# A change to a kernel

A Trainium2 kernel in Tile. Each change is traced through the code before it is run; then its result is given, and at the end why.

## The inputs

From the reference program:

~~~python
kernel_name = 'mk_conv_preact_d2_conv_nchw512_53fb84'
~~~

The reference program's inputs, by name, type and shape:

~~~text
x: float32 [8, 512, 64, 64]
L0_conv_w_q: float32 [512, 512]
L0_conv_w_off1: float32 [64]
L0_conv_b_off1: float32 [64]
L0_conv_w_off2: float32 [2, 64]
L0_conv_w_kv: float32 [1024, 512]
L0_conv_w_out: float32 [512, 512]
L0_conv_b_out: float32 [512]
L1_conv_conv_w: float32 [32, 512]
L1_conv_conv_b: float32 [32]
L1_conv_dw_w: float32 [32, 1, 3, 3]
L1_conv_dw_b: float32 [32]
L1_conv_fc1_w: float32 [256, 1024]
L1_conv_fc1_b: float32 [256]
L1_conv_fc2_w: float32 [1024, 256]
L1_conv_fc2_b: float32 [1024]
L1_conv_de_w: float32 [32, 1, 3, 3]
L1_conv_de_b: float32 [32]
L1_conv_out_w: float32 [512, 32]
L1_conv_out_b: float32 [512]
~~~

## The kernel

This version passes the check below.

~~~python
from contextlib import ExitStack
import concourse.bass as bass
import concourse.tile as tile
from concourse import mybir
from concourse._compat import with_exitstack
from concourse.masks import make_identity
F32 = mybir.dt.float32
I32 = mybir.dt.int32
AF = mybir.ActivationFunctionType
ALU = mybir.AluOpType
AX = mybir.AxisListType
PSUM = bass.MemoryType.PSUM
DRAM = bass.MemoryType.DRAM
P = 128
B = 8
C = 512
NCC = C // P
HW = 64
N = HW * HW
TP = 512
NT = N // TP
NQ = TP // P
HEADS = 8
DH = 64
NK = 256
SCALE = 0.125
OFF_SCALE = 4.0
CB = 32
ROWS = 16
NB = NK + 32
EPS = 1e-5
V_WOFF1, V_BOFF1, V_BOUT, V_CONVB = 0, 1, 2, 6
V_DWW, V_DWB, V_DEW, V_DEB, V_OUTB, V_FC1B, V_OFF2 = 7, 16, 17, 26, 27, 31, 33
V_N = 37
K_GRP, K_BASE, K_GRPNO = 0, 128, 160
K_N = 176
LOGIT_MAX = 60.0
@with_exitstack
def kernel_body(
    ctx: ExitStack,
    tc: tile.TileContext,
    x: bass.AP,
    w_qT: bass.AP,
    w_kvT: bass.AP,
    w_outT: bass.AP,
    conv_wT: bass.AP,
    fc1_wT: bass.AP,
    fc2_wT: bass.AP,
    fc2_bias: bass.AP,
    out_wT: bass.AP,
    vecs: bass.AP,
    consts: bass.AP,
    out: bass.AP,
):
    nc = tc.nc
    xs = x.rearrange("b (cc p) n -> b p cc n", p=P)
    outs = out.rearrange("b (cc p) n -> b p cc n", p=P)
    cpool = ctx.enter_context(tc.tile_pool(name="cpool", bufs=1))
    esp = ctx.enter_context(tc.tile_pool(name="esp", bufs=4))
    t2 = ctx.enter_context(tc.tile_pool(name="t2", bufs=2))
    gp = ctx.enter_context(tc.tile_pool(name="gp", bufs=2))
    small = ctx.enter_context(tc.tile_pool(name="small", bufs=1))
    ps_s = ctx.enter_context(tc.tile_pool(name="ps_s", bufs=2, space=PSUM))
    ps_a = ctx.enter_context(tc.tile_pool(name="ps_a", bufs=1, space=PSUM))
    ps_mm = ctx.enter_context(tc.tile_pool(name="ps_mm", bufs=2, space=PSUM))
    dpool = ctx.enter_context(tc.tile_pool(name="dpool", bufs=2, space=DRAM))
    regions = [cpool.tile([P, NCC, N], F32, name=f"image{j}") for j in range(2)]
    spares = [cpool.tile([P, NCC, TP], F32, name=f"spare{j}") for j in range(2)]
    wbuf = cpool.tile([P, NCC, TP], F32, name="wbuf")
    wflat = wbuf.rearrange("p a n -> p (a n)")
    wout = cpool.tile([P, NCC, C], F32, name="wout")
    kt = cpool.tile([P, NCC, NK], F32, name="kt")
    vt = cpool.tile([P, 2, C], F32, name="vt")
    convw = cpool.tile([P, NCC, CB], F32, name="convw")
    outw = cpool.tile([P, C], F32, name="outw")
    fc2b = cpool.tile([P, NB], F32, name="fc2b")
    place = {b: b for b in range(B)}
    region = {b: b % 2 for b in range(B)}
    def spot(b, k):
        j = region[b]
        k %= NT + 1
        return spares[j] if k == NT else regions[j][:, :, k * TP : (k + 1) * TP]
    def x_tile(b, t):
        return spot(b, t + 1)
    def q_tile(b, t):
        return spot(b, t)
    def out_tile(b, t):
        return spot(b, t - 1)
    ident = cpool.tile([P, P], F32, name="ident")
    make_identity(nc, ident)
    cst = cpool.tile([P, K_N], F32, name="cst")
    nc.sync.dma_start(cst, consts)
    vec = cpool.tile([P, V_N], F32, name="vec")
    nc.sync.dma_start(vec, vecs)
    nhalf = cpool.tile([P, NCC], F32, name="nhalf")
    nc.vector.memset(nhalf, -0.5)
    sel = cpool.tile([P, NCC, DH], F32, name="sel")
    nc.vector.memset(sel, 0.0)
    for hp in range(NCC):
        nc.vector.memset(sel[:, hp, hp::NCC], 1.0)
    fold = cpool.tile([P, CB], F32, name="fold")
    nc.vector.tensor_add(fold, ident[:, 0:CB], ident[:, CB : 2 * CB])
    for j in range(2, 4):
        nc.vector.tensor_add(fold, fold, ident[:, j * CB : (j + 1) * CB])
    bounds = cpool.tile([P, B, NCC], F32, name="bounds")
    def load_wq():
        nc.sync.dma_start(wbuf, w_qT.rearrange("(cc p) o -> p cc o", p=P))
    def load_wkv(part):
        wv = w_kvT.rearrange("(cc p) o -> p cc o", p=P)
        nc.sync.dma_start(wbuf, wv[:, :, part * C : (part + 1) * C])
    def load_weights_late():
        nc.sync.dma_start(wout, w_outT.rearrange("(cc p) o -> p cc o", p=P))
        nc.sync.dma_start(convw, conv_wT.rearrange("(cc p) o -> p cc o", p=P))
        nc.sync.dma_start(outw, out_wT)
        nc.sync.dma_start(fc2b, fc2_bias)
    def col(k, n=1):
        return vec[:, k : k + n]
    def drain(*gens):
        for gen in gens:
            for _ in gen:
                pass
    def new_stats(which, b):
        return small.tile([P, NCC, NT, 6], F32, tag=f"st{which}", name=f"st{which}_{b}")
    def group_stats(st, which, b):
        nm = f"{which}_{b}"
        mv = small.tile([P, NCC, 2], F32, tag="mv", name=f"mv{nm}")
        for cc in range(NCC):
            nc.vector.bn_aggr(mv[:, cc, :], st[:, cc].rearrange("p t s -> p (t s)"))
        mean, var = mv[:, :, 0], mv[:, :, 1]
        yield None
        gps = ps_mm.tile([P, TP], F32, tag="mm", name=f"gps{nm}")
        nc.tensor.matmul(gps[:, :NCC], cst[:, K_GRP : K_GRP + P], mean, start=True, stop=True)
        gs = small.tile([P, 2, NCC], F32, tag=f"gs{which}", name=f"gs{nm}")
        nc.vector.tensor_copy(gs[:, 0], gps[:, :NCC])
        dv = small.tile([P, NCC], F32, tag="dv", name=f"dv{nm}")
        nc.vector.tensor_sub(dv, mean, gs[:, 0])
        nc.vector.tensor_mul(dv, dv, dv)
        nc.vector.tensor_add(dv, dv, var)
        yield None
        gps2 = ps_mm.tile([P, TP], F32, tag="mm", name=f"gpsb{nm}")
        nc.tensor.matmul(gps2[:, :NCC], cst[:, K_GRP : K_GRP + P], dv, start=True, stop=True)
        ve = small.tile([P, NCC], F32, tag="ve", name=f"ve{nm}")
        nc.vector.tensor_scalar_add(ve, gps2[:, :NCC], EPS)
        nc.gpsimd.tensor_tensor(gs[:, 1], ve, nhalf, ALU.pow)
        yield None
        return gs
    both_pools = ((t2, "t2"), (gp, "g"))
    def load_x(b, order=range(NT)):
        for t in order:
            nc.sync.dma_start(x_tile(b, t), xs[place[b]][:, :, t * TP : (t + 1) * TP])
    def norm_x(b, st, order=range(NT)):
        for t in order:
            for cc in range(NCC):
                nc.vector.bn_stats(st[:, cc, t, :], x_tile(b, t)[:, cc, :])
                yield None
    def project_q(b, st, mq, qd, pools):
        gs = yield from group_stats(st, 0, b)
        qd_px = qd.rearrange("(g h p j) d -> h p g (j d)", g=HEADS, p=P, j=2)
        def normalise(t):
            xt = x_tile(b, t)
            for cc in range(NCC):
                nc.gpsimd.tensor_scalar(
                    xt[:, cc, :],
                    xt[:, cc, :],
                    gs[:, 0, cc : cc + 1],
                    gs[:, 1, cc : cc + 1],
                    ALU.subtract,
                    ALU.mult,
                )
        def by_pixel(t, k, bank=(ps_a, "pa")):
            h, ch = divmod(k, 2)
            px = q_tile(b, t)[:, :, 2 * P * h : 2 * P * (h + 1)].rearrange(
                "p c (n j) -> p c j n", j=2
            )
            pt = bank[0].tile([P, 2, 2 * P], F32, tag=bank[1], name=f"pqt_{b}_{t}_{k}")
            for j in range(2):
                for i in range(2):
                    nc.tensor.transpose(
                        pt[:, j, i * P : (i + 1) * P], px[:, 2 * ch + i, j, :], ident
                    )
            pool, tag = pools[k % len(pools)]
            qr = pool.tile([P, C], F32, tag=tag, name=f"qr_{b}_{t}_{k}")
            qr_out = qr.rearrange("p (g j d) -> p j g d", j=2, d=DH)
            qr_in = pt.rearrange("p j (g d) -> p j g d", d=DH)
            if k % 2:
                nc.vector.tensor_copy(qr_out, qr_in)
            else:
                nc.scalar.copy(qr_out, qr_in)
            nc.sync.dma_start(
                qd_px[2 * t + h, :, 4 * ch : 4 * ch + 4, :],
                qr.rearrange("p (g m) -> p g m", g=4),
            )
        normalise(0)
        yield None
        for t in range(NT):
            xt, qt = x_tile(b, t), q_tile(b, t)
            if t + 1 < NT:
                normalise(t + 1)
            for oc in range(NCC):
                pq = ps_mm.tile([P, TP], F32, tag="mm", name=f"pq_{b}_{t}_{oc}")
                for cc in range(NCC):
                    nc.tensor.matmul(
                        pq,
                        wbuf[:, cc, oc * P : (oc + 1) * P],
                        xt[:, cc, :],
                        start=(cc == 0),
                        stop=(cc == NCC - 1),
                    )
                nc.scalar.copy(qt[:, oc, :], pq)
                yield 4
                if t:
                    by_pixel(t - 1, oc)
                    yield 0.64
            if mq is not None:
                nc.vector.tensor_reduce(
                    mq[:, t, :], qt, axis=AX.X, op=ALU.max, apply_absolute_value=True
                )
        for q in range(NQ):
            by_pixel(NT - 1, q, ((ps_a, "pa"), (ps_mm, "mm"))[q % 2])
            yield 0.64
            if q % 2:
                yield None
    def sample(b, qd):
        while phase[0] == 0:
            yield None
        flat = spares[region[b]].rearrange("p a n -> p (a n)")
        qs = flat[:, : NCC * NK].rearrange("p (c k) -> p c k", c=NCC)
        feats = flat[:, NCC * NK :].rearrange("p (c k) -> p c k", c=NCC)
        for cc in range(NCC):
            grid = regions[region[b]][:, cc, :].rearrange("p (i r j k) -> p i r j k", i=16, r=4, k=4)
            nc.scalar.activation(
                qs[:, cc, :].rearrange("p (i j) -> p i j", i=16),
                grid[:, :, 0, :, 0],
                AF.Gelu,
                bias=col(V_BOFF1),
                scale=col(V_WOFF1),
            )
        yield None
        po = ps_mm.tile([P, TP], F32, tag="mm", name=f"po_{b}")
        for h in range(2):
            for hp in range(NCC):
                k = h * 16 + hp * 4
                nc.tensor.matmul(
                    po[:, k : k + 4],
                    qs[:, hp, h * P : (h + 1) * P],
                    col(V_OFF2, 4),
                    start=True,
                    stop=True,
                )
        pos = small.tile([P, 32], F32, tag="pos", name=f"pos_{b}")
        nc.scalar.activation(pos, po[:, :32], AF.Tanh)
        yield None
        nc.vector.scalar_tensor_tensor(
            pos, pos, OFF_SCALE, cst[:, K_BASE : K_BASE + 32], ALU.mult, ALU.add
        )
        nc.vector.tensor_scalar(pos, pos, 2.0 / 15.0, -1.0, ALU.mult, ALU.add)
        nc.vector.tensor_scalar(pos, pos, 1.0, float(HW), ALU.add, ALU.mult)
        nc.vector.tensor_scalar(pos, pos, -1.0, 0.5, ALU.add, ALU.mult)
        ci = small.tile([P, 32], I32, tag="ci", name=f"ci_{b}")
        nc.vector.tensor_copy(ci, pos)
        lo = small.tile([P, 32], F32, tag="lo", name=f"lo_{b}")
        wgt = small.tile([P, 2, 32], F32, tag="wgt", name=f"wgt_{b}")
        nc.vector.tensor_copy(lo, ci)
        nc.vector.tensor_tensor(wgt[:, 0, :], lo, pos, ALU.is_gt)
        nc.vector.tensor_sub(lo, lo, wgt[:, 0, :])
        nc.vector.tensor_scalar(lo, lo, 0.0, float(HW - 2), ALU.max, ALU.min)
        nc.vector.tensor_sub(wgt[:, 0, :], pos, lo)
        nc.vector.tensor_scalar_add(wgt[:, 1, :], wgt[:, 0, :], -1.0)
        nc.vector.scalar_tensor_tensor(wgt, wgt, -1.0, wgt, ALU.mult, ALU.max)
        nc.vector.tensor_scalar(wgt, wgt, -1.0, 1.0, ALU.mult, ALU.add)
        nc.vector.tensor_scalar_max(wgt, wgt, 0.0)
        lov = lo.rearrange("p (hg a) -> p hg a", a=2)
        wgtv = wgt.rearrange("p k (hg a) -> p k hg a", a=2)
        rowf = small.tile([P, 2, 16], F32, tag="rowf", name=f"rowf_{b}")
        wt = small.tile([P, 2, 16, 2], F32, tag="wt", name=f"wt_{b}")
        nc.vector.scalar_tensor_tensor(
            rowf[:, 0, :], cst[:, K_GRPNO : K_GRPNO + 16], float(N), lov[:, :, 0], ALU.mult, ALU.add
        )
        nc.vector.scalar_tensor_tensor(
            rowf[:, 0, :], lov[:, :, 1], float(HW), rowf[:, 0, :], ALU.mult, ALU.add
        )
        nc.vector.tensor_scalar_add(rowf[:, 1, :], rowf[:, 0, :], float(HW))
        for ky in range(2):
            for kx in range(2):
                nc.vector.tensor_mul(wt[:, ky, :, kx], wgtv[:, ky, :, 1], wgtv[:, kx, :, 0])
        row = small.tile([P, 2, 16], I32, tag="row", name=f"row_{b}")
        nc.vector.tensor_copy(row, rowf)
        held = []
        acc = [flat[:, h * C : (h + 1) * C].rearrange("p (g d) -> p g d", d=DH) for h in range(2)]
        def weigh(h, half, ky, g):
            i = h * HEADS + 4 * half
            w = wt[:, ky, i : i + 4, :].unsqueeze(3).to_broadcast([P, 4, 2, DH])
            a = acc[h][:, 4 * half : 4 * half + 4, :]
            nc.vector.tensor_mul(g, g, w)
            if ky == 0:
                nc.vector.tensor_add(a, g[:, :, 0, :], g[:, :, 1, :])
            else:
                nc.vector.tensor_add(a, a, g[:, :, 0, :])
                nc.vector.tensor_add(a, a, g[:, :, 1, :])
        def to_channels(h):
            pt = ps_mm.tile([P, TP], F32, tag="mm", name=f"pf_{b}_{h}")
            for cc in range(NCC):
                nc.tensor.transpose(
                    pt[:, cc * P : (cc + 1) * P],
                    acc[h][:, 2 * cc : 2 * cc + 2, :].rearrange("p g d -> p (g d)"),
                    ident,
                )
            nc.scalar.copy(
                feats[:, :, h * P : (h + 1) * P], pt.rearrange("p (c k) -> p c k", c=NCC)
            )
        steps = [(h, half, ky) for h in range(2) for half in range(2) for ky in range(2)]
        for n in range(len(steps) + 3):
            if n >= 3 and n % 4 == 2:
                to_channels((n - 3) // 4)
            if 2 <= n < len(steps) + 2:
                weigh(*steps[n - 2], held.pop(0))
            if n < len(steps):
                h, half, ky = steps[n]
                g = gp.tile([P, 4, 2, DH], F32, tag="g", name=f"g_{b}_{n}")
                for i in range(4):
                    k = h * HEADS + 4 * half + i
                    nc.gpsimd.indirect_dma_start(
                        g[:, i, :, :].rearrange("p j d -> p (j d)"),
                        None,
                        qd[:, :],
                        bass.IndirectOffsetOnAxis(ap=row[:, ky, k : k + 1], axis=0),
                    )
                held.append(g)
            yield None
            if n % 2:
                yield None
    def feats_of(b):
        flat = spares[region[b]].rearrange("p a n -> p (a n)")
        return flat[:, NCC * NK :].rearrange("p (c k) -> p c k", c=NCC)
    def project_k(b, mq):
        feats = feats_of(b)
        for oc in range(NCC):
            pk = ps_mm.tile([P, TP], F32, tag="mm", name=f"pk_{b}_{oc}")
            for cc in range(NCC):
                nc.tensor.matmul(
                    pk[:, :NK],
                    wbuf[:, cc, oc * P : (oc + 1) * P],
                    feats[:, cc, :],
                    start=(cc == 0),
                    stop=(cc == NCC - 1),
                )
            nc.scalar.mul(kt[:, oc, :], pk[:, :NK], SCALE)
        load_wkv(1)
        if mq is not None:
            mk = small.tile([P, 2, NCC], F32, tag="mk", name=f"mk_{b}")
            nc.vector.tensor_reduce(
                mk[:, 0, :], kt, axis=AX.X, op=ALU.max, apply_absolute_value=True
            )
            nc.vector.tensor_reduce(
                mk[:, 1, :], mq.rearrange("p t c -> p c t"), axis=AX.X, op=ALU.max
            )
            nc.vector.tensor_mul(bounds[:, b, :], mk[:, 0, :], mk[:, 1, :])
    def project_v(b):
        feats = feats_of(b)
        for h in range(2):
            pv = ps_mm.tile([P, TP], F32, tag="mm", name=f"pv_{b}_{h}")
            for cc in range(NCC):
                nc.tensor.matmul(
                    pv,
                    feats[:, cc, h * P : (h + 1) * P],
                    wbuf[:, cc, :],
                    start=(cc == 0),
                    stop=(cc == NCC - 1),
                )
            nc.scalar.copy(vt[:, h, :], pv)
    exps, sums = {}, {}
    def logits(b, t, hp):
        qt = q_tile(b, t)
        es = exps[b, t, hp] = []
        for kc in range(2):
            ps = ps_s.tile([P, 2, TP], F32, tag="s", name=f"ps_{b}_{t}_{hp}_{kc}")
            for a in range(2):
                r = DH * a
                nc.tensor.matmul(
                    ps[:, a, :],
                    kt[r : r + DH, hp, kc * P : (kc + 1) * P],
                    qt[r : r + DH, hp, :],
                    start=True,
                    stop=True,
                )
            e = esp.tile([P, 2, TP], F32, tag="es", name=f"es_{b}_{t}_{hp}_{kc}")
            nc.scalar.activation(e, ps, AF.Exp)
            es.append(e)
    def weighted_values(b, t, hp):
        es = exps.pop((b, t, hp))
        pa = ps_a.tile([P, TP], F32, tag="pa", name=f"pa_{b}_{t}_{hp}")
        for kc in range(2):
            for a in range(2):
                hd = 2 * hp + a
                nc.tensor.matmul(
                    pa[a * DH : (a + 1) * DH, :],
                    vt[:, kc, hd * DH : (hd + 1) * DH],
                    es[kc][:, a, :],
                    start=(kc == 0),
                    stop=(kc == 1),
                )
        nc.scalar.copy(q_tile(b, t)[:, hp, :], pa)
        sums[b, t, hp] = es
    def add_exps(b, t, hp):
        es = sums[b, t, hp]
        nc.vector.tensor_add(es[0], es[0], es[1])
    denominators, unscaled = {}, []
    def sum_exps(b, t, hp):
        e = sums.pop((b, t, hp))[0]
        if hp == 0:
            denominators[b, t] = ps_a.tile([P, TP], F32, tag="pn", name=f"pn_{b}_{t}")
        pn = denominators[b, t]
        for a in range(2):
            nc.tensor.matmul(
                pn[a * DH : (a + 1) * DH, :],
                sel[:, hp, :],
                e[:, a, :],
                start=(hp == 0),
                stop=(hp == NCC - 1),
            )
        if hp == NCC - 1:
            rn = small.tile([P, TP], F32, tag="rn", name=f"rn_{b}_{t}")
            nc.vector.reciprocal(rn, denominators.pop((b, t)))
            unscaled.extend((b, t, k, rn) for k in range(NCC))
    def scale_two():
        for _ in range(min(2, len(unscaled))):
            b, t, hp, rn = unscaled.pop(0)
            rb = small.tile([P, TP], F32, tag="rb", name=f"rb_{b}_{t}_{hp}")
            nc.vector.stream_shuffle(rb, rn, [hp] * 32)
            ao = q_tile(b, t)[:, hp, :]
            nc.vector.tensor_mul(ao, ao, rb)
    def load_residual(b, t, oc):
        nc.sync.dma_start(
            out_tile(b, t)[:, oc, :], xs[place[b]][:, oc, t * TP : (t + 1) * TP]
        )
    def project_out(b, t, oc, st):
        ao, xt = q_tile(b, t), out_tile(b, t)
        pp = ps_mm.tile([P, TP], F32, tag="mm", name=f"pp_{b}_{t}_{oc}")
        for hp in range(NCC):
            nc.tensor.matmul(
                pp,
                wout[:, hp, oc * P : (oc + 1) * P],
                ao[:, hp, :],
                start=(hp == 0),
                stop=(hp == NCC - 1),
            )
        nc.vector.scalar_tensor_tensor(
            xt[:, oc, :], pp, col(V_BOUT + oc), xt[:, oc, :], ALU.add, ALU.add
        )
        nc.vector.bn_stats(st[:, oc, t, :], xt[:, oc, :])
    def store(b, t):
        nc.sync.dma_start(outs[place[b]][:, :, t * TP : (t + 1) * TP], out_tile(b, t))
    def attention_max(b, t):
        qt = q_tile(b, t)
        for hp in range(NCC):
            pa = ps_a.tile([P, TP], F32, tag="pa", name=f"pa_{b}_{t}_{hp}")
            for a in range(2):
                hd, r = 2 * hp + a, DH * a
                nm = f"{b}_{t}_{hd}"
                ps = ps_s.tile([P, NQ, NK], F32, tag="s", name=f"ps_{nm}")
                for q in range(NQ):
                    nc.tensor.matmul(
                        ps[:, q, :],
                        qt[r : r + DH, hp, q * P : (q + 1) * P],
                        kt[r : r + DH, hp, :],
                        start=True,
                        stop=True,
                    )
                sm = small.tile([P, 2, NQ], F32, tag="sm", name=f"sm_{nm}")
                nc.vector.tensor_reduce(sm[:, 0, :], ps, axis=AX.X, op=ALU.max, negate=True)
                es = esp.tile([P, NQ, NK], F32, tag="es", name=f"es_{nm}")
                for q in range(NQ):
                    nc.scalar.activation(
                        es[:, q, :],
                        ps[:, q, :],
                        AF.Exp,
                        bias=sm[:, 0, q : q + 1],
                        accum_out=sm[:, 1, q : q + 1],
                    )
                nc.vector.reciprocal(sm[:, 1, :], sm[:, 1, :])
                nc.vector.tensor_mul(es, es, sm[:, 1, :].unsqueeze(2).to_broadcast([P, NQ, NK]))
                for kc in range(2):
                    pt = ps_mm.tile([P, TP], F32, tag="mm", name=f"pe_{nm}_{kc}")
                    for q in range(NQ):
                        nc.tensor.transpose(
                            pt[:, q * P : (q + 1) * P], es[:, q, kc * P : (kc + 1) * P], ident
                        )
                    et = t2.tile([P, TP], F32, tag="t2", name=f"et_{nm}_{kc}")
                    nc.vector.tensor_copy(et, pt)
                    nc.tensor.matmul(
                        pa[r : r + DH, :],
                        vt[:, kc, hd * DH : (hd + 1) * DH],
                        et,
                        start=(kc == 0),
                        stop=(kc == 1),
                    )
            nc.scalar.copy(qt[:, hp, :], pa)
    def layer1(b, st, add, place, v):
        w2 = {}
        for half in range(2):
            for oc, (pool, tag) in enumerate(both_pools):
                w2[half, oc] = pool.tile([P, 2 * NK], F32, tag=tag, name=f"w2_{b}_{half}_{oc}")
                nc.sync.dma_start(
                    w2[half, oc],
                    fc2_wT[oc * P : (oc + 1) * P, half * 2 * NK : (half + 1) * 2 * NK],
                )
        gs = yield from group_stats(st, 1, b)
        cw = small.tile([P, NCC, CB], F32, tag="cw", name=f"cw_{b}")
        nc.vector.tensor_mul(cw, convw, gs[:, 1].unsqueeze(2).to_broadcast([P, NCC, CB]))
        yield None
        py = [ps_mm.tile([P, TP], F32, tag="mm", name=f"py_{b}_{h}") for h in range(2)]
        for h in range(2):
            for cc in range(NCC):
                for rb in range(4):
                    nc.tensor.matmul(
                        py[h][rb * CB : (rb + 1) * CB, :],
                        cw[:, cc, :],
                        out_tile(b, 2 * rb + h)[:, cc, :],
                        start=(cc == 0),
                        stop=(cc == NCC - 1),
                    )
        y = wflat[:, : (ROWS + 1) * (HW + 1)].rearrange("p (r c) -> p r c", c=HW + 1)
        nc.vector.memset(y[:, :, 0:1], 0.0)
        nc.vector.memset(y[0:CB, 0:1, :], 0.0)
        for h in range(2):
            nc.scalar.copy(
                y[:, 1 + 8 * h : 9 + 8 * h, 1:], py[h].rearrange("p (r c) -> p r c", c=HW)
            )
        pb = ps_mm.tile([P, TP], F32, tag="mm", name=f"pb_{b}")
        for cc in range(NCC):
            for rb in range(4):
                nc.tensor.matmul(
                    pb[rb * CB : (rb + 1) * CB, 0:1],
                    cw[:, cc, :],
                    gs[:, 0, cc : cc + 1],
                    start=(cc == 0),
                    stop=(cc == NCC - 1),
                )
        yb = small.tile([P, 1], F32, tag="yb", name=f"yb_{b}")
        nc.vector.tensor_sub(yb, col(V_CONVB), pb[:, 0:1])
        nc.vector.tensor_scalar_add(y[:, 1:, 1:], y[:, 1:, 1:], yb)
        for rb in range(1, 4):
            nc.vector.tensor_copy(
                y[rb * CB : (rb + 1) * CB, 0, 1:], y[(rb - 1) * CB : rb * CB, ROWS, 1:]
            )
        w1 = [place[:, rb, :].rearrange("p (h o) -> p h o", h=2) for rb in range(4)]
        f1 = fc1_wT.rearrange("(k p) o -> p k o", p=P)
        for rb in range(4):
            nc.sync.dma_start(w1[rb], f1[:, 2 * rb : 2 * rb + 2, :])
        yield None
        o = (ROWS + 1) * (HW + 1)
        z = wflat[:, o : o + NK]
        z3 = z.rearrange("p (i j) -> p i j", j=32)
        for k in range(9):
            ki, kj = divmod(k, 3)
            yk = y[:, ki : ki + 15 : 2, kj : kj + 63 : 2]
            w = col(V_DWW + k)
            if k == 0:
                nc.vector.tensor_scalar(z3, yk, w, col(V_DWB), ALU.mult, ALU.add)
            else:
                nc.vector.scalar_tensor_tensor(z3, yk, w, z3, ALU.mult, ALU.add)
        yield None
        pz = ps_mm.tile([P, TP], F32, tag="mm", name=f"pz_{b}")
        for h in range(2):
            nc.tensor.transpose(pz[:, h * P : (h + 1) * P], z[:, h * P : (h + 1) * P], ident)
        o += NK
        zT = wflat[:, o : o + 2 * P].rearrange("p (h c) -> p h c", h=2)
        nc.vector.tensor_copy(zT, pz[:, : 2 * P].rearrange("p (h c) -> p h c", h=2))
        yield None
        ph = ps_mm.tile([P, TP], F32, tag="mm", name=f"ph_{b}")
        for k in range(8):
            rb, h = divmod(k, 2)
            j = k % 4
            nc.tensor.matmul(
                ph[j * CB : (j + 1) * CB, : 2 * P],
                zT[:, h, rb * CB : (rb + 1) * CB],
                w1[rb][:, h, :],
                start=(k < 4),
                stop=(k >= 4),
            )
        parts4 = z
        nc.scalar.copy(parts4, ph[:, : 2 * P])
        yield None
        pt = ps_mm.tile([P, TP], F32, tag="mm", name=f"pht_{b}")
        for oc in range(2):
            nc.tensor.matmul(
                pt[:, oc * CB : (oc + 1) * CB],
                parts4[:, oc * P : (oc + 1) * P],
                fold,
                start=True,
                stop=True,
            )
        hT = small.tile([P, 2, CB], F32, tag="hT", name=f"hT_{b}")
        for oc in range(2):
            nc.vector.tensor_scalar_add(
                hT[:, oc, :], pt[:, oc * CB : (oc + 1) * CB], col(V_FC1B + oc)
            )
        yield None
        pu = ps_mm.tile([P, TP], F32, tag="mm", name=f"pu_{b}")
        for n0, n, rbs in ((0, NK, 4), (NK, 32, 3)):
            for oc in range(2):
                for rb in range(rbs):
                    half, c0 = divmod(rb * NK + n0, 2 * NK)
                    nc.tensor.matmul(
                        pu[rb * CB : (rb + 1) * CB, n0 : n0 + n],
                        hT[:, oc, :],
                        w2[half, oc][:, c0 : c0 + n],
                        start=(oc == 0),
                        stop=(oc == 1),
                    )
        o += 2 * P
        u = wflat[:, o : o + 9 * 33].rearrange("p (i j) -> p i j", j=33)
        nc.vector.memset(u[:, :, 32:33], 0.0)
        nc.vector.memset(u[3 * CB :, 8:9, :], 0.0)
        for r, n in ((slice(0, 3 * CB), 9), (slice(3 * CB, P), 8)):
            nc.vector.tensor_tensor(
                u[r, :n, 0:32],
                pu[r, : n * 32].rearrange("p (i j) -> p i j", j=32),
                fc2b[r, : n * 32].rearrange("p (i j) -> p i j", j=32),
                ALU.add,
            )
        for h in range(2):
            for a in range(2):
                for c in range(2):
                    vk = v[:, h, :].rearrange("p (r c) -> p r c", c=HW)[:, a::2, c::2]
                    taps = [
                        (3 * wr + wc, dr, dc)
                        for wr, dr in (((2, 0), (0, 1)) if a else ((1, 0),))
                        for wc, dc in (((2, 0), (0, 1)) if c else ((1, 0),))
                    ]
                    for n, (k, dr, dc) in enumerate(taps):
                        uk = u[:, 4 * h + dr : 4 * h + dr + 4, dc : dc + 32]
                        w = col(V_DEW + k)
                        if n == 0:
                            nc.vector.tensor_scalar(vk, uk, w, col(V_DEB), ALU.mult, ALU.add)
                        else:
                            nc.vector.scalar_tensor_tensor(vk, uk, w, vk, ALU.mult, ALU.add)
            yield None
        products = [(h, oc, rb) for h in range(2) for oc in range(NCC) for rb in range(4)]
        for step in range(len(products)):
            room = 2 + step % 2
            done = []
            for i in range(min(room, len(products))):
                h, oc, rb = products.pop(0)
                pool, tag = ((ps_mm, "mm"), (ps_a, "pa"))[i == 0]
                po = pool.tile([P, TP], F32, tag=tag, name=f"po1_{b}_{h}_{oc}_{rb}")
                nc.tensor.matmul(
                    po,
                    outw[rb * CB : (rb + 1) * CB, oc * P : (oc + 1) * P],
                    v[rb * CB : (rb + 1) * CB, h, :],
                    start=True,
                    stop=True,
                )
                done.append((2 * rb + h, oc, po))
            for t, oc, po in done:
                add(b, t, oc, po)
            if not products:
                break
            yield None
    def add_in_place(b, t, oc, po):
        xt = out_tile(b, t)[:, oc, :]
        nc.vector.scalar_tensor_tensor(xt, po, col(V_OUTB + oc), xt, ALU.add, ALU.add)
        if oc == NCC - 1:
            store(b, t)
    def layer1_last(b, st, other):
        return layer1(b, st, add_in_place, spot(other, 0), wbuf[:, 0:2, :])
    parts = {}
    def add_in_dram(b, t, oc, po):
        k = parts[b] = parts.get(b, -1) + 1
        if k % 3 < 2:
            pool, tag = both_pools[k % 3]
            part = pool.tile([P, TP], F32, tag=tag, name=f"part_{b}_{t}_{oc}")
        else:
            part = spot(b, 0)[:, 2 + k // 3 % 2, :]
        nc.scalar.activation(part, po, AF.Identity, bias=col(V_OUTB + oc))
        nc.gpsimd.dma_start(
            outs[place[b]][:, oc, t * TP : (t + 1) * TP], part, accum_op=ALU.add
        )
    ROUNDS = NT * NCC
    phase = [1]
    LAG = NCC + 1
    names = [(b, t, hp) for b in range(B) for t in range(NT) for hp in range(NCC)]
    st1s, mqs = {}, {}
    def next_image(b):
        n = b + 1
        if b:
            free = spot(b - 1, 0)
            first = layer1(
                b - 1, st1s.pop(b - 1), add_in_dram, free, free[:, 0:2, :]
            )
            other = iter(())
            if n < B:
                st = new_stats(0, n)
                blocks = norm_x(n, st)
                other = ready_q(n, st)
            first_load, first_block = 6, 10
            loads = {first_load + 3 * t // 2: t for t in range(NT)}
            slot = 0
            while first:
                if next(first, "end") == "end":
                    first = None
                if n < B:
                    if slot in loads:
                        load_x(n, (loads[slot],))
                    if slot == max(loads) + 1:
                        load_wq()
                    if slot >= first_block and phase[0]:
                        for _ in range(5):
                            if blocks and next(blocks, "end") == "end":
                                blocks = None
                    if blocks is None:
                        next(other)
                slot += 1
                yield None
            yield from other
        if n < B:
            yield from sample(n, qds[n])
    qds = {}
    def ready_q(n, st):
        qds[n] = dpool.tile([N * HEADS, DH], F32, tag="qd", name=f"qd_{n}")
        mqs[n] = small.tile([P, NT, NCC], F32, tag=f"mq{n % 2}", name=f"mq_{n}")
        yield from project_q(n, st, mqs[n], qds[n], both_pools if n > 1 else both_pools[:1])
        load_wkv(0)
    with tc.manual_schedule():
        load_x(0, range(1))
        load_wq()
        load_x(0, range(1, NT))
        load_x(1)
        load_weights_late()
        st = new_stats(0, 0)
        drain(norm_x(0, st), ready_q(0, st))
        load_wq()
        st = new_stats(0, 1)
        drain(norm_x(1, st))
        other = ready_q(1, st)
        for step in sample(0, qds[0]):
            room = 7
            while room > 0:
                room -= next(other, 7) or 7
        drain(other)
        project_k(0, mqs.pop(0))
        project_v(0)
        load_wkv(0)
        logits(*names[0])
        for g in range(len(names) + LAG):
            b, r = divmod(g, ROUNDS)
            if r == 0 and b < B:
                beside = next_image(b)
                st1s[b] = new_stats(1, b)
            def fill(room):
                while room > 0:
                    done = next(beside, None)
                    if done is None:
                        break
                    room -= done
            if 0 <= g - 1 < len(names):
                sum_exps(*names[g - 1])
            if g < len(names):
                weighted_values(*names[g])
            if g + 1 < len(names):
                logits(*names[g + 1])
            if g < len(names):
                add_exps(*names[g])
            scale_two()
            phase[0] = 0
            if r >= LAG:
                fill(37)
            if g - LAG >= 0:
                ob, ot, oc = names[g - LAG]
                project_out(ob, ot, oc, st1s[ob])
                if oc == NCC - 1 and ob < B - 1:
                    store(ob, ot)
            k = g + 1 - LAG
            if 0 <= k < len(names) and k % NCC < 2:
                for oc in (2 * (k % NCC), 2 * (k % NCC) + 1):
                    load_residual(*names[k - k % NCC + oc])
            phase[0] = 1
            if r >= LAG - 1:
                fill(37)
            if b + 1 < B:
                if r == ROUNDS - 2:
                    drain(beside)
                    project_k(b + 1, mqs.pop(b + 1))
                if r == ROUNDS - 1:
                    project_v(b + 1)
        drain(layer1_last(B - 1, st1s.pop(B - 1), B - 2))
    halves = wflat[:, :P]
    nc.vector.memset(halves, 0.0)
    for r in (0, DH):
        nc.vector.memset(halves[r : r + DH, r : r + DH], 1.0)
    pf = ps_mm.tile([P, TP], F32, tag="mm", name="pf_bound")
    nc.tensor.matmul(
        pf[:, : B * NCC], halves, bounds.rearrange("p b c -> p (b c)"), start=True, stop=True
    )
    fl = small.tile([P, 2], F32, tag="fl", name="fl")
    nc.vector.tensor_reduce(fl[:, 0:1], pf[:, : B * NCC], axis=AX.X, op=ALU.max)
    nc.vector.tensor_scalar(fl[:, 1:2], fl[:, 0:1], LOGIT_MAX, None, ALU.is_gt)
    pc = ps_mm.tile([P, TP], F32, tag="mm", name="pf_count")
    ones = wflat[:, P : 2 * P]
    nc.vector.memset(ones, 1.0)
    nc.tensor.matmul(pc[:, 0:1], ones, fl[:, 1:2], start=True, stop=True)
    count = small.tile([P, 1], I32, tag="count", name="count")
    nc.vector.tensor_copy(count, pc[:, 0:1])
    large = nc.values_load(count[0:1, 0:1], min_val=0, max_val=P)
    with tc.If(large > 0):
        with tc.For_i(0, B, 1) as i:
            b = "m"
            place[b], region[b] = i, 0
            qd = dpool.tile([N * HEADS, DH], F32, tag="qd", name=f"qd_{b}")
            load_wq()
            load_x(b)
            st0, st1 = new_stats(0, b), new_stats(1, b)
            drain(norm_x(b, st0), project_q(b, st0, None, qd, both_pools), sample(b, qd))
            load_wkv(0)
            project_k(b, None)
            project_v(b)
            for t in range(NT):
                attention_max(b, t)
                for oc in range(NCC):
                    load_residual(b, t, oc)
                    project_out(b, t, oc, st1)
            drain(layer1_last(b, st1, 1))
def kernel(**inputs):
    import numpy as np
    import concourse.bacc as _bacc
    from concourse.bass_utils import run_bass_kernel_spmd as _run
    i = {k: np.asarray(v) for k, v in inputs.items()}
    f4 = np.float32
    def quad(a):
        return np.tile(a, (P // a.shape[0], 1))
    def cols(a):
        return a.reshape(-1, P).T
    off2 = np.zeros((P, 4), f4)
    off2[:DH, 0:2] = i["L0_conv_w_off2"].T
    off2[DH:, 2:4] = i["L0_conv_w_off2"].T
    vecs = np.concatenate(
        [
            quad(i["L0_conv_w_off1"][:, None]),
            quad(i["L0_conv_b_off1"][:, None]),
            cols(i["L0_conv_b_out"]),
            quad(i["L1_conv_conv_b"][:, None]),
            quad(i["L1_conv_dw_w"].reshape(CB, 9)),
            quad(i["L1_conv_dw_b"][:, None]),
            quad(i["L1_conv_de_w"].reshape(CB, 9)),
            quad(i["L1_conv_de_b"][:, None]),
            cols(i["L1_conv_out_b"]),
            cols(i["L1_conv_fc1_b"]),
            off2,
        ],
        axis=1,
    )
    fc2_wT = np.zeros((2 * P, 4 * NK + 32), f4)
    fc2_wT[:, : 4 * NK] = i["L1_conv_fc2_w"].T
    fc2_b = np.zeros(4 * NK + 32, f4)
    fc2_b[: 4 * NK] = i["L1_conv_fc2_b"]
    fc2_bias = np.repeat(np.stack([fc2_b[r * NK : r * NK + NB] for r in range(4)]), CB, axis=0)
    consts = np.zeros((P, K_N), f4)
    consts[:, K_GRP : K_GRP + P] = np.kron(np.eye(P // 16), np.full((16, 16), 1 / 16))
    p = np.arange(P)
    base = np.zeros((P, 2, HEADS, 2), f4)
    for h in range(2):
        base[:, h, :, 0] = (h * 8 + p // 16)[:, None]
    base[:, :, :, 1] = (p % 16)[:, None, None]
    consts[:, K_BASE : K_BASE + 32] = base.reshape(P, 32)
    consts[:, K_GRPNO : K_GRPNO + 16] = np.tile(np.arange(HEADS), 2)
    arrays = {
        "x": i["x"].reshape(B, C, N),
        "w_qT": i["L0_conv_w_q"].T,
        "w_kvT": i["L0_conv_w_kv"].T,
        "w_outT": i["L0_conv_w_out"].T,
        "conv_wT": i["L1_conv_conv_w"].T,
        "fc1_wT": i["L1_conv_fc1_w"].T,
        "fc2_wT": fc2_wT,
        "fc2_bias": fc2_bias,
        "out_wT": quad(i["L1_conv_out_w"].T),
        "vecs": vecs,
        "consts": consts,
    }
    arrays = {f"in_{k}_dram": np.ascontiguousarray(v) for k, v in arrays.items()}
    nc = _bacc.Bacc("TRN2", target_bir_lowering=False, num_devices=1)
    args = [
        nc.dram_tensor(k, v.shape, mybir.dt.from_np(v.dtype), kind="ExternalInput").ap()
        for k, v in arrays.items()
    ]
    args.append(nc.dram_tensor("out_dram", (B, C, N), F32, kind="ExternalOutput").ap())
    with tile.TileContext(nc) as tc:
        kernel_body(tc, *args)
    r = _run(nc, [arrays], core_ids=[0])
    return r.results[0]["out_dram"].reshape(B, C, HW, HW)
~~~

## The check

Each version is built for the chip and then run in the instruction-level simulator with its race detector on. The run must end, and the outputs must be finite and agree with the reference within bounds. A version can fail by a data race, a semaphore race, a deadlock, NaN or inf, wrong values, a read of memory that it has not written, or a refusal by the build. The simulator fills memory that was never written with NaN and refuses most reads of bytes that still belong to an earlier tile. Tile gives a tile its slot at its first write; tiles of one tag take their slots in the order in which the code first writes them, while other ready work may be reordered; a deadlock over slots is found when the kernel is built.

## Change 1, to the kernel above

~~~diff
--- before.py
+++ after.py
@@ -1,4 +1,5 @@
 from contextlib import ExitStack
+from itertools import chain, islice
 import concourse.bass as bass
 import concourse.tile as tile
 from concourse import mybir
@@ -159,7 +160,7 @@
         def normalise(t):
             xt = x_tile(b, t)
             for cc in range(NCC):
-                nc.gpsimd.tensor_scalar(
+                (nc.vector if b == t == 0 else nc.gpsimd).tensor_scalar(
                     xt[:, cc, :],
                     xt[:, cc, :],
                     gs[:, 0, cc : cc + 1],
@@ -332,20 +333,21 @@
     def feats_of(b):
         flat = spares[region[b]].rearrange("p a n -> p (a n)")
         return flat[:, NCC * NK :].rearrange("p (c k) -> p c k", c=NCC)
-    def project_k(b, mq):
+    def project_k(b, mq, w=None):
         feats = feats_of(b)
         for oc in range(NCC):
             pk = ps_mm.tile([P, TP], F32, tag="mm", name=f"pk_{b}_{oc}")
             for cc in range(NCC):
                 nc.tensor.matmul(
                     pk[:, :NK],
-                    wbuf[:, cc, oc * P : (oc + 1) * P],
+                    (w[cc // 2][:, cc % 2] if w else wbuf[:, cc])[:, oc * P : (oc + 1) * P],
                     feats[:, cc, :],
                     start=(cc == 0),
                     stop=(cc == NCC - 1),
                 )
             nc.scalar.mul(kt[:, oc, :], pk[:, :NK], SCALE)
-        load_wkv(1)
+        if w is None:
+            load_wkv(1)
         if mq is not None:
             mk = small.tile([P, 2, NCC], F32, tag="mk", name=f"mk_{b}")
             nc.vector.tensor_reduce(
@@ -355,7 +357,7 @@
                 mk[:, 1, :], mq.rearrange("p t c -> p c t"), axis=AX.X, op=ALU.max
             )
             nc.vector.tensor_mul(bounds[:, b, :], mk[:, 0, :], mk[:, 1, :])
-    def project_v(b):
+    def project_v(b, w=None):
         feats = feats_of(b)
         for h in range(2):
             pv = ps_mm.tile([P, TP], F32, tag="mm", name=f"pv_{b}_{h}")
@@ -363,7 +365,7 @@
                 nc.tensor.matmul(
                     pv,
                     feats[:, cc, h * P : (h + 1) * P],
-                    wbuf[:, cc, :],
+                    w[cc // 2][:, cc % 2] if w else wbuf[:, cc, :],
                     start=(cc == 0),
                     stop=(cc == NCC - 1),
                 )
@@ -495,7 +497,7 @@
                         stop=(kc == 1),
                     )
             nc.scalar.copy(qt[:, hp, :], pa)
-    def layer1(b, st, add, place, v):
+    def layer1(b, st, add, banks, place, v):
         w2 = {}
         for half in range(2):
             for oc, (pool, tag) in enumerate(both_pools):
@@ -637,13 +639,12 @@
                             nc.vector.scalar_tensor_tensor(vk, uk, w, vk, ALU.mult, ALU.add)
             yield None
         products = [(h, oc, rb) for h in range(2) for oc in range(NCC) for rb in range(4)]
-        for step in range(len(products)):
-            room = 2 + step % 2
+        while products:
             done = []
-            for i in range(min(room, len(products))):
+            for po in banks(f"po1_{b}_{len(products)}"):
+                if not products:
+                    break
                 h, oc, rb = products.pop(0)
-                pool, tag = ((ps_mm, "mm"), (ps_a, "pa"))[i == 0]
-                po = pool.tile([P, TP], F32, tag=tag, name=f"po1_{b}_{h}_{oc}_{rb}")
                 nc.tensor.matmul(
                     po,
                     outw[rb * CB : (rb + 1) * CB, oc * P : (oc + 1) * P],
@@ -654,16 +655,35 @@
                 done.append((2 * rb + h, oc, po))
             for t, oc, po in done:
                 add(b, t, oc, po)
-            if not products:
-                break
             yield None
-    def add_in_place(b, t, oc, po):
-        xt = out_tile(b, t)[:, oc, :]
-        nc.vector.scalar_tensor_tensor(xt, po, col(V_OUTB + oc), xt, ALU.add, ALU.add)
-        if oc == NCC - 1:
-            store(b, t)
+    def few_banks(name):
+        for i in range(2 + phase[0]):
+            pool, tag = ((ps_mm, "mm"), (ps_a, "pa"))[i == 0]
+            yield pool.tile([P, TP], F32, tag=tag, name=f"{name}_{i}")
+    def all_banks(name):
+        for i in range(2):
+            ps = ps_s.tile([P, 2, TP], F32, tag="s", name=f"{name}_{i}")
+            for a in range(2):
+                yield ps[:, a, :]
     def layer1_last(b, st, other):
-        return layer1(b, st, add_in_place, spot(other, 0), wbuf[:, 0:2, :])
+        odd = iter((k, cc) for k in range(1, NT) for cc in range(NCC))
+        def add(b, t, oc, po):
+            xt = out_tile(b, t)[:, oc, :]
+            o = outs[place[b]][:, oc, t * TP : (t + 1) * TP]
+            if oc % 2:
+                k, cc = next(odd)
+                part = spot(other, k)[:, cc, :]
+                nc.scalar.activation(part, po, AF.Identity, bias=col(V_OUTB + oc))
+                nc.gpsimd.dma_start(o, part, accum_op=ALU.add)
+            else:
+                nc.vector.scalar_tensor_tensor(xt, po, col(V_OUTB + oc), xt, ALU.add, ALU.add)
+                nc.sync.dma_start(o, xt)
+        return layer1(b, st, add, all_banks, spot(other, 0), wbuf[:, 0:2, :])
+    def store_odd(b, t):
+        for oc in range(1, NCC, 2):
+            nc.sync.dma_start(
+                outs[place[b]][:, oc, t * TP : (t + 1) * TP], out_tile(b, t)[:, oc, :]
+            )
     parts = {}
     def add_in_dram(b, t, oc, po):
         k = parts[b] = parts.get(b, -1) + 1
@@ -686,7 +706,7 @@
         if b:
             free = spot(b - 1, 0)
             first = layer1(
-                b - 1, st1s.pop(b - 1), add_in_dram, free, free[:, 0:2, :]
+                b - 1, st1s.pop(b - 1), add_in_dram, few_banks, free, free[:, 0:2, :]
             )
             other = iter(())
             if n < B:
@@ -694,6 +714,7 @@
                 blocks = norm_x(n, st)
                 other = ready_q(n, st)
             first_load, first_block = 6, 10
+            started = False
             loads = {first_load + 3 * t // 2: t for t in range(NT)}
             slot = 0
             while first:
@@ -708,8 +729,9 @@
                         for _ in range(5):
                             if blocks and next(blocks, "end") == "end":
                                 blocks = None
-                    if blocks is None:
+                    if blocks is None and (first is None or not started):
                         next(other)
+                        started = True
                 slot += 1
                 yield None
             yield from other
@@ -720,27 +742,37 @@
         qds[n] = dpool.tile([N * HEADS, DH], F32, tag="qd", name=f"qd_{n}")
         mqs[n] = small.tile([P, NT, NCC], F32, tag=f"mq{n % 2}", name=f"mq_{n}")
         yield from project_q(n, st, mqs[n], qds[n], both_pools if n > 1 else both_pools[:1])
-        load_wkv(0)
+        if n:
+            load_wkv(0)
     with tc.manual_schedule():
-        load_x(0, range(1))
+        load_x(0)
         load_wq()
-        load_x(0, range(1, NT))
         load_x(1)
+        wkv = [
+            [esp.tile([P, 2, C], F32, tag="es", name=f"wkv_{i}_{j}") for j in range(2)]
+            for i in range(2)
+        ]
+        for i in range(2):
+            for j in range(2):
+                w = w_kvT.rearrange("(cc p) o -> p cc o", p=P)
+                nc.sync.dma_start(wkv[i][j], w[:, 2 * j : 2 * j + 2, i * C : (i + 1) * C])
         load_weights_late()
         st = new_stats(0, 0)
-        drain(norm_x(0, st), ready_q(0, st))
-        load_wq()
-        st = new_stats(0, 1)
-        drain(norm_x(1, st))
-        other = ready_q(1, st)
+        drain(norm_x(0, st))
+        st = (st, new_stats(0, 1))
+        other = ready_q(1, st[1])
+        ahead = chain(norm_x(1, st[1]), islice(other, 4))
+        for n, step in enumerate(ready_q(0, st[0])):
+            if n >= 3 * NCC:
+                next(ahead, None)
+        drain(ahead)
         for step in sample(0, qds[0]):
             room = 7
             while room > 0:
                 room -= next(other, 7) or 7
+        project_k(0, mqs.pop(0), wkv[0])
+        project_v(0, wkv[1])
         drain(other)
-        project_k(0, mqs.pop(0))
-        project_v(0)
-        load_wkv(0)
         logits(*names[0])
         for g in range(len(names) + LAG):
             b, r = divmod(g, ROUNDS)
@@ -755,21 +787,21 @@
                     room -= done
             if 0 <= g - 1 < len(names):
                 sum_exps(*names[g - 1])
+            scale_two()
             if g < len(names):
                 weighted_values(*names[g])
             if g + 1 < len(names):
                 logits(*names[g + 1])
             if g < len(names):
                 add_exps(*names[g])
-            scale_two()
             phase[0] = 0
             if r >= LAG:
                 fill(37)
             if g - LAG >= 0:
                 ob, ot, oc = names[g - LAG]
                 project_out(ob, ot, oc, st1s[ob])
-                if oc == NCC - 1 and ob < B - 1:
-                    store(ob, ot)
+                if oc == NCC - 1:
+                    (store if ob < B - 1 else store_odd)(ob, ot)
             k = g + 1 - LAG
             if 0 <= k < len(names) and k % NCC < 2:
                 for oc in (2 * (k % NCC), 2 * (k % NCC) + 1):
@@ -819,6 +851,7 @@
                 for oc in range(NCC):
                     load_residual(b, t, oc)
                     project_out(b, t, oc, st1)
+                store_odd(b, t)
             drain(layer1_last(b, st1, 1))
 def kernel(**inputs):
     import numpy as np
~~~

### Trace

1. Hunks, in order.
- Import of `chain`, `islice`.
- `normalise`: tile 0 of image 0 moves to VectorE; reads `gs` (tag `gs0`, pool `small`).
- `project_k`, `project_v`: optional weights `w`; `load_wkv(1)` skipped when `w` is given.
- `layer1`: product banks come from `banks`; `few_banks` (tags `pa`, `mm`), `all_banks` (tag `s`).
- `layer1_last`: odd `oc` goes through `spot(other, k)` and an accumulating DMA; new `store_odd`.
- `next_image`: `started` limits `next(other)`.
- `ready_q`: `load_wkv(0)` only for `n > 0`.
- Prologue: four `wkv` tiles in tag `es`; statistics and first steps of image 1 interleaved into `ready_q(0)`; tags `st0`, `mv`, `gs0`, `mm`; one `load_wq()` and one `load_wkv(0)` removed.
- Main loop: `scale_two()` earlier; `store_odd` for image 7; `store_odd` in the fallback loop.

2. `normalise` on VectorE. In-place fp32 `tensor_scalar` on SBUF with two fp32 pointer scalars, all starting at partition 0: legal. `gs[:, 0]` is written by `tensor_copy` and `gs[:, 1]` by the GpSimd `pow`, both before `normalise(0)`. For `b = "m"` the test is false and GpSimd runs it.

3. `wkv` and `wbuf`. Each `wkv` tile is [128, 2, 512] fp32, 4096 bytes a partition, the size of an `es` tile; four tiles take the four slots. `w[cc // 2][:, cc % 2]` is row block `2j + cc % 2 = cc`, columns `i*C` onward: K for `i = 0`, V for `i = 1`. Their last readers, `project_k(0)` and `project_v(0)`, stand before `logits(*names[0])`, the first new `es` tile. `wbuf` keeps `w_q` through both Q projections because `if n:` skips the load for image 0. `ready_q(1)` ends with `load_wkv(0)`, image 0's rounds run no `layer1`, and `project_k(1)` at `r = 30` finds K weights.

4. Yield count of `ready_q(0)`. `group_stats` yields at n = 0, 1, 2, and the yield after `normalise(0)` is n = 3. Tile t = 0 gives four yields, n = 4..7. Each later tile gives eight: t = 1 is n = 8..15, t = 5 is n = 40..47, t = 6 is n = 48..55. `normalise(t + 1)` stands at the head of trip t, so `normalise(7)` of image 0 is written only when the generator resumes after n = 47.

5. Progress of `ahead`. `next(ahead, None)` starts at n = 12. `norm_x` has 8 × 4 = 32 yields: n = 12..43. It writes `st0_1` in the single `st0` slot; the last reader of `st0_0` is `bn_aggr` at n = 0, so that slot is free. Then `islice(other, 4)`:
- n = 44: `bn_aggr` into `mv0_1`; `mv0_0` was last read in image 0's `group_stats`.
- n = 45: matmul `gps`, then `nc.vector.tensor_copy(gs[:, 0], gps[:, :NCC])`, the first write of `gs0_1`.
- n = 46: `gps2`, `ve`, then `nc.gpsimd.tensor_tensor(gs[:, 1], ve, nhalf, ALU.pow)`.
- n = 47: `normalise(0)` of image 1, on GpSimd since `b = 1`.

6. Is the `gs0` slot free at n = 45? `project_q` calls `group_stats(st, 0, b)` for both images, so both tiles carry `tag=f"gs{which}"` = `gs0`, and `small` has `bufs=1`. `gs0_0` is released after all its readers. These include the four GpSimd `tensor_scalar` of `normalise(7)`, which step 4 places after n = 47. So the write at n = 45 must wait for instructions written later.

In the written order the GpSimd stream is: `normalise(6)` of image 0, `pow` into `gs0_1`, `normalise(0)` of image 1, `normalise(7)` of image 0. The Trainium skill, "TensorE: Matmul & The Clock Gate", states that GpSimd's queue is strict FIFO per core. `pow` writes `gs0_1` and reads `ve`, which descends from `dv` and `gs0_1[:, 0]`. It needs the slot, the slot needs `normalise(7)`, and `normalise(7)` stands behind `pow`. That is a cycle.

The threshold is four short. Without the four leading yields, trip t = 6 would begin at n = 44, equal to 12 + 32; with them it begins after n = 47. The earlier code drained `ready_q(0, st)` before image 1's `group_stats`, and that order is what the diff removes.

One escape exists: `normalise(7)` needs no new slot, so a scheduler that lifts it ahead of `pow` breaks the cycle. The block is under `tc.manual_schedule()`, whose definition is not printed. In the order as written, the slot cannot be granted.

7. `few_banks`. Each `fill` advances one slot: slot 0 at `r = 4`, phase 1, so even slots are phase 1. `layer1` yields three times in `group_stats` (slots 0–2), then `cw`, conv, depthwise, transpose, fc1, `hT` (3–8), and the two halves (9, 10). Products start at slot 11, phase 0: 2, 3, 2, 3 and so on, 30 after slot 22, the last 2 at slot 23. No tile is left unwritten. A step holds at most one `pa` and two `mm`, matching `bufs`, and each is read by `add` in the same step. Each row tile has its own tile and bank.

8. `started`. `blocks` runs five per even slot from 10: 30 after slot 20, end at slot 22, where `next(other)` runs `bn_aggr`. Slot 23 skips; slot 24 has `first is None` and takes the second step; `yield from other` continues. `load_wq()` at slot 17 precedes the first `pq`, and `drain(beside)` at `r = 30` runs in phase 1, so the loop at the head of `sample` exits.

9. `scale_two()`. For tile t, `sum_exps` of hp = 3 is at g = 4t + 4 and fills `unscaled`. Two head pairs are scaled at 4t + 4, two at 4t + 5, before `project_out` of oc = 0 at g = 4t + 5. Last tile: g = 256, 257, and `project_out` starts at 257. The rounds match the earlier ones.

10. `layer1_last`. `all_banks` gives four banks a step, 32 = 8 × 4; `rb` 0 and 1 go to `ps[:, 0, :]` and `ps[:, 1, :]`, each a whole 2 KiB bank. There are 16 odd products against 28 `odd` entries, using `spot(6, 1..4)` in `regions[0]`, dead after image 6's `layer1`, and apart from `spot(6, 0)` holding `w1`. Odd channels: `store_odd` writes the residual at oc = 3 of each tile, and GpSimd, the legal queue for accumulation, later adds `po` plus bias once on the same `outs` range, a dependency Tile draws from the access history. Even channels are added in SBUF and stored once. In the fallback loop `store_odd` overwrites the odd blocks first, and `other = 1` names `regions[1]`, unused there.

11. Weighing. Steps 2, 3 and 7–10 close. The one fault is the `gs0` slot in step 6, in the prologue, before any attention work. It is certain in the written order and avoided only if the build moves `normalise(7)` ahead of `pow`. The forecast is a deadlock over that slot, found when the kernel is built.

Verdict before the run: it deadlocks (chance of passing: 17 in 100).

### Result

The version deadlocked.

~~~text
DeadlockException: Deadlock detected!
Tile gs0_1_563 (needed by I-564, InstTensorCopy from kernel.py::135) is waiting for a slot of tag 'gs0' of pool 'small' (bufs=1); all of that tag's slots are held by gs0_0_188.
If the tiles on a line above must be live at the same time, raise bufs= for their tag or give some of them another tag.
  line 919, in kernel: with tile.TileContext(nc) as tc:
~~~

## Trying a fix

Step 6 found it: gs0_1, needed by the InstTensorCopy at n = 45, waits for the single gs0 slot that gs0_0 holds until image 0's normalise(7), written after n = 47. The repair must start `ahead` later; more gs0 buffers would also serve but cost SBUF.

~~~diff
--- before.py
+++ after.py
@@ -764,5 +764,5 @@
         ahead = chain(norm_x(1, st[1]), islice(other, 4))
         for n, step in enumerate(ready_q(0, st[0])):
-            if n >= 3 * NCC:
+            if n >= 4 * NCC:
                 next(ahead, None)
         drain(ahead)
~~~

With the threshold at 16, the 32 yields of `norm_x` fill n = 16 to 47, `bn_aggr` comes at n = 48 and the copy into `gs0_1` at n = 49. Image 0's `normalise(7)` is written before the yield n = 48, so every reader of `gs0_0` precedes that write. No space is added. The four steps end at n = 51, well inside image 0's projection. The remaining risk is a later fault in the last layer or fallback loop that the build error hid. Chance of passing: 84 in 100.

The patched version passed the check.

The run confirms that a start at n = 16 frees the `gs0` slot in time, and it showed no second fault; the patched version was not run on a chip. The patch cures the fault and keeps the interleaving, with image 1's statistics four yields later. "The repair must start `ahead` later" is too strong: it is enough to move the first write of `gs0_1`, so delaying just the `islice` steps would do.

## Why change 1 failed

Rule, from the code and the message: with `bufs=1`, the slot of `gs0` passes to the next image's tile only after the last reader of the old one; in this block, under `tc.manual_schedule()`, that reader must not be written, on its engine, behind an instruction that depends on the new tile's first write. In the original kernel `drain(norm_x(0, st), ready_q(0, st))` finished image 0's Q projection before image 1's statistics began.

On a chip. The build stops while the instructions are being ordered, so no program exists and nothing reaches a chip.

The trace in hindsight. Steps 4 to 6 decided it.

Step 6's "The threshold is four short" is false. A start at n = 15 puts the copy at n = 48, after `normalise(7)` (not run); the patched version starts at n = 16.

Step 6 left open whether the unprinted `tc.manual_schedule()` lets `normalise(7)` move ahead; the deadlock shows it did not. Step 10 assumed Tile orders the accumulating DMA after `store_odd` on `outs`; the patched version keeps those lines and the race detector did not object. The trace named no second fault.

To carry over. When two generators that allocate the same `bufs=1` tag are interleaved under `tc.manual_schedule()`, count their yields and check that the new tile's first write is written after the last reader of the old tile, including look-ahead readers such as `normalise(t + 1)`.
